# A change to a kernel

A Trainium2 kernel in raw Bass. Each change is traced through the code before it is run; then its result is given, and at the end why.

## The inputs

From the reference program:

~~~python
kernel_name = 'mk_adaln_ffn_d2_seqx_r4_22ac69'
~~~

The reference program's inputs, by name, type and shape:

~~~text
x: float32 [8, 256, 512]
cond_2048: float32 [8, 512]
L0_cond_W_emb: float32 [512, 1024]
L0_cond_b_emb: float32 [1024]
L0_cond_g_norm: float32 [512]
L0_cond_W_qkv: float32 [512, 1536]
L0_cond_g_q: float32 [32]
L0_cond_g_k: float32 [32]
L0_cond_W_out: float32 [512, 512]
L0_ffn_w_up_q: int32 [2048, 512]
L0_ffn_w_up_scale: float32 [2048, 8]
L0_ffn_b_up: float32 [2048]
L0_ffn_w_up_lora_a: float32 [512, 16]
L0_ffn_w_up_lora_b: float32 [16, 2048]
L0_ffn_w_down_q: int32 [512, 2048]
L0_ffn_w_down_scale: float32 [512, 32]
L0_ffn_b_down: float32 [512]
L0_ffn_w_down_lora_a: float32 [2048, 16]
L0_ffn_w_down_lora_b: float32 [16, 512]
L1_cond_coupling: float32 [512, 512]
L1_cond_bias: float32 [512]
L1_ffn_Wr: float32 [512, 8]
L1_ffn_Wg: float32 [8, 512, 352]
L1_ffn_Wu: float32 [8, 512, 352]
L1_ffn_Wd: float32 [8, 352, 512]
L1_ffn_Sg: float32 [512, 1408]
L1_ffn_Su: float32 [512, 1408]
L1_ffn_Sd: float32 [1408, 512]
L1_ffn_Wsg: float32 [512, 1]
~~~

## The kernel

This version passes the check below. Parts that the changes do not touch are left out, as marked.

~~~python
import concourse.bass as bass
from concourse import mybir
from contextlib import ExitStack
F32, F16, BF16, I32 = mybir.dt.float32, mybir.dt.float16, mybir.dt.bfloat16, mybir.dt.int32
ALU = mybir.AluOpType
ACT = mybir.ActivationFunctionType
AX = mybir.AxisListType
P = 128
E1, F1, FS = 8, 352, 1408
LANES = P // E1
TE = F1 // LANES
TS = FS // P
TILES = TE + TS
Q_BITS = 8
B, T, N = 8, 256, 512
NC = N // P
HEADS, DH = 16, 32
HPC = P // DH
H0 = 2048
HC = H0 // P
QBLOCK = 64
R = 16
PIECE = 1024
PIECES = 2 * NC * H0 // PIECE
DT, EPSILON, ALPHA, BETA, CLAMP = 0.01, 0.08, 0.7, 0.8, 20.0
def layer0(nc, dram, xs, wk, w_split):
    ctx = ExitStack()
    with ctx:
        sb = lambda n, s, d=F32: ctx.enter_context(nc.sbuf_tensor(n, s, d))
        sem = lambda n: ctx.enter_context(nc.semaphore(n))
# ... lines 31 to 44 left out
        sq = work[:, 0:1024].rearrange("p (c t) -> p c t", c=NC)
# ... lines 46 to 71 left out
        bank = [ctx.enter_context(nc.psum_tensor(f"l0bank{i}", [P, 512], F32)) for i in range(8)]
# ... lines 73 to 75 left out
        S = {n: sem("l0_" + n) for n in names}
# ... lines 77 to 80 left out
        RELUS = HC // 2
        def ffn_schedule():
            heads, n = [], 4
            for h in range(HEADS):
                k = 2 if h < 12 else 1
                heads.append(list(range(n, n + k)))
                n += k
            assert n == 2 * HC
            return [0, 1], [2, 3], heads
# ... lines 90 to 117 left out
            def load_half(tile, a, reads):
                sp.wait_ge(S["half_read"], reads)
                sp.sem_inc(S["seq"], 1)
                sp.dma_start(half_in[a][:], dram["w_tiles"][bass.ds(tile, 1), :, a * N:(a + 1) * N].rearrange("o p n -> (o p) n")).then_inc(half_loaded[a], 16)
# ... lines 122 to 167 left out
            def link(ins):
                steps[0] += 1
                ins.then_inc(S["gmax"], 1)
                pl.wait_ge(S["gmax"], steps[0])
# ... lines 172 to 205 left out
            def relu(n, j):
                act.wait_ge(S["p_up"], n * RELUS + j + 1)
                for i in range(2):
                    ins = act.activation(hid[:, 2 * j + i, :], D[j % 2][:, i * T:(i + 1) * T], ACT.Relu, bias=b_up[:, 2 * j + i:2 * j + i + 1])
                ins.then_inc(S["a_up"], 1)
# ... lines 211 to 216 left out
                def square(c):
                    act.wait_ge(S["p_qk"], b * NC + c + 1)
                    act.activation(sqh[:, c % 2], G[c % 2][:].rearrange("p (a t) -> p a t", a=2), ACT.Square).then_inc(S["a_sq"], 1)
# ... lines 220 to 304 left out
                def head_norm(c):
                    pe.wait_ge(S["a_sq"], b * NC + c + 1)
                    if c >= 2:
                        pe.wait_ge(S["a_hr"], b * NC + c - 1)
                    mm(Rb[c % 2][:], headones[:], sqh[:, c % 2].rearrange("p a t -> p (a t)"), start=True, stop=True).then_inc(S["p_hr"], 1)
# ... lines 310 to 325 left out
                def scores(h):
                    c, r = h // HPC, DH * (h % HPC)
                    if h == 0:
                        pe.wait_ge(S["d_qk"], b * NC + NC)
                    if h >= 2:
                        pe.wait_ge(S["a_exp"], b * HEADS + h - 1)
                    for qc in range(2):
                        ins = mm(G[h % 2][:, qc * T:(qc + 1) * T], qk[r:r + DH, c, 0, qc * P:(qc + 1) * P], qk[r:r + DH, c, 1, :], start=True, stop=True)
                    ins.then_inc(S["p_s"], 1)
                def transposed(h):
                    pe.wait_ge(S["a_exp"], b * HEADS + h + 1)
                    if h >= 2:
                        pe.wait_ge(S["d_pt"], b * HEADS + h - 1)
                    for kc in range(2):
                        for qc in range(2):
                            ins = nc.tensor.transpose(Rb[h % 2][:, kc * T + qc * P:kc * T + (qc + 1) * P], pr[:, h % 2, qc, kc * P:(kc + 1) * P], ident[:])
                    ins.then_inc(S["p_t"], 1)
                def weighted(h):
                    pe.wait_ge(S["d_pt"], b * HEADS + h + 1)
                    if h == 0:
                        pe.wait_ge(S["a_v"], b * 2 + 2)
                    for qc in range(2):
                        for kc in range(2):
                            ins = mm(Ob[qc][:, h * DH:(h + 1) * DH], prT[:, h % 2, kc, qc * P:(qc + 1) * P], v[:, kc, h * DH:(h + 1) * DH],
                                     start=(kc == 0), stop=(kc == 1))
                    if h == HEADS - 1:
                        ins.then_inc(S["p_pv"], 1)
# ... lines 353 to 390 left out
        def _(dve):
            count = [0]
            def link(ins, at=None):
                count[0] += 1
                ins.then_inc(S["chain"], 1)
                dve.wait_ge(S["chain"], count[0] if at is None else at + count[0])
            dve.wait_ge(S["vec_in"], 48)
            dve.wait_ge(S["mm_ss"], 1)
# ... lines 399 to 404 left out
            KD = 2
            def restore(h):
                u = h % 2
                dmas = [3 if n < PIECES // 2 else 5 for n in range(PIECES)]
                dve.wait_ge(codes_in[u], 16 * sum(dmas[u:h + 1:2]))
                dve.scalar_tensor_tensor(scales[u], codes[u], 7.5, scales[u], ALU.subtract, ALU.mult).then_inc(S["scaled"], 1)
                dve.wait_ge(S["mm_lora"], h + 1)
                dve.wait_ge(S["scaled"], h + 1)
# ... lines 413 to 419 left out
            def second(n, i):
                dve.wait_ge(S["p_dn"], n * 2 + i + 1)
                for c in (2 * i, 2 * i + 1):
                    slot = xv[:, c, bass.ds(n, 1), :].rearrange("p o t -> p (o t)")
                    ins = dve.scalar_tensor_tensor(slot, D[i][:, (c % 2) * T:(c % 2 + 1) * T], bias2[:, c:c + 1], slot, ALU.add, ALU.add)
                ins.then_inc(S["d_x2"], 1)
            def batch(b, ffn):
# ... lines 427 to 438 left out
                def row_max(h):
                    dve.wait_ge(S["p_s"], b * HEADS + h + 1)
                    dve.tensor_reduce(nmax[:, h % 2, :], G[h % 2][:].rearrange("p (a t) -> p a t", a=2), AX.X, ALU.max, negate=True).then_inc(S["d_max"], 1)
                row_max(0)
                for h in range(HEADS):
# ... lines 444 to 465 left out
                for i in range(2):
                    dve.wait_ge(S["p_wo"], b * 2 + i + 1)
                    if i == 0:
                        dve.wait_ge(S["d_ot"], b * 2 + 2)
                    dve.tensor_tensor(x1[:, 2 * i:2 * i + 2, :].rearrange("p a t -> p (a t)"), G[i][:], oT[:, 2 * i:2 * i + 2, :].rearrange("p a t -> p (a t)"), ALU.add).then_inc(S["d_x1"], 1)
                assert count[0] == KD
            batch(0, False)
# ... lines 473 to 476 left out
G = 32
NG = T // G
GT = G * B
W = NC * B
RK = [DT / 2, DT / 2, DT, DT / 6]
SHIFT = 2.0 ** 13
def linear_terms():
    import numpy as np
    q, p, d, q2, q3, q4 = np.eye(6)
    e = EPSILON * BETA
    p2 = p + DT / 2 * e * (q - p)
    p3 = p + DT / 2 * e * (q2 - p2)
    p4 = p + DT * e * (q3 - p3)
    rows = [q + RK[0] * (d - p / BETA), q + RK[1] * (d - p2 / BETA), q + RK[2] * (d - p3 / BETA),
            (-q + q2 + 2 * q3 + q4) / 3 + RK[3] * (d - p4 / BETA),
            (-p + p2 + 2 * p3 + p4) / 3 + RK[3] * e * (q4 - p4)]
    return np.array(rows)
def layer1(nc, dram, xs, wk, w_split, out):
    ctx = ExitStack()
    with ctx:
        sb = lambda n, s, d=F32: ctx.enter_context(nc.sbuf_tensor(n, s, d))
        sem = lambda n: ctx.enter_context(nc.semaphore(n))
        cT = sb("cT", [P, NC, N])
        chi = sb("chi", [P, NC, N], F16)
        clo = sb("clo", [P, NC, N], F16)
        kp = sb("kp", [P, 8])
        b_scan = sb("b_scan1", [P, NC])
        unshift = sb("unshift", [P, NC])
        state = [sb(f"state{s}", [P, W]) for s in range(4)]
        qraw = sb("qraw", [P, W])
        pst = sb("pst", [P, W])
        th = sb("th", [P, NC, 2, B], F16)
        t32 = sb("t32", [P, W])
        sq = sb("sq1", [P, W]); cub = sb("cub", [P, W]); base = sb("base", [P, W]); part = sb("part", [P, W])
        cq, cp, cd = (sb(n, [P, 5, W]) for n in ("coef_q", "coef_p", "coef_d"))
        c2 = sb("coef2", [P, 3, W]); c3 = sb("coef3", [P, 2, W]); c4 = sb("coef4", [P, 2, W])
        A = [sb(f"lin{u}", [P, 5, W]) for u in range(2)]
        md, mp_ = (sb(n, [P, 5, W]) for n in ("from_drive", "from_p"))
        mq = sb("from_q", [P, 4, W])
        ms, ms3, ms4 = (sb(n, [P, r, W]) for n, r in (("from_q2", 3), ("from_q3", 2), ("from_q4", 2)))
        zeros = sb("zeros", [P, 512], BF16)
        trace = sb("trace", [P, NC, G, B])
        qg = sb("qg", [P, NC, GT])
        qh = sb("qh", [P, 2, NC, GT], F16)
# ... lines 521 to 525 left out
        rt = sb("rt", [P, 2, E1 + 1]); top = sb("top", [P, 2, 8]); topi = sb("topi", [P, 2, 8], mybir.dt.uint32); topf = sb("topf", [P, 2, 8])
        ex = sb("ex", [P, 2, E1 + 1]); es = sb("es", [P, 2, 4]); msk = sb("msk", [P, 2, 2, E1]); wide = sb("wide", [P, 2, 2, P])
        neg = sb("neg", [P, 2])
        gates = sb("gates", [P, 2, GT])
        sg = sb("sg", [P, GT]); ha = sb("ha", [P, GT]); hb = sb("hb", [P, GT]); hg = sb("hg", [P, 2, GT])
        oo = sb("oo", [P, NC, G, B])
        pscan = ctx.enter_context(nc.psum_tensor("pscan", [P, NC, 2, B], F32))
        pg = ctx.enter_context(nc.psum_tensor("pg", [P, 512], F32))
        pu = ctx.enter_context(nc.psum_tensor("pu", [P, 512], F32))
        pd = [ctx.enter_context(nc.psum_tensor(f"pd{i}", [P, 512], F32)) for i in range(2)]
        pr_ = ctx.enter_context(nc.psum_tensor("prouter", [P, 512], F32))
        names = ("cin vin eye par mx kps scale_rdy linit coef th_ready t32_ready sq_ready tl_ready ic_ready q_ready clip_ready pclip_ready e_ready "
                 "traced lin_ready copied q_high q_low dchain pchain wg0 wg1 wd0 wd1 up_done dn_done gate_done sg_ready ha_ready hb_ready hid_ready fin out_ready stored "
                 "spseq plseq dveseq rt_mm rt_max rt_exp rt_wide rt_tr gates_ready rchain rachain").split()
        S = {n: sem("l1_" + n) for n in names}
        wsem = [S["wg0"], S["wg1"]]; dsem = [S["wd0"], S["wd1"]]
        block = ctx.enter_context(nc.Block())
        v3 = lambda ap: ap.rearrange("p (c b) -> p c b", b=B)
        xv = xs[:, 0:NC * B * T].rearrange("p (c b t) -> p c b t", c=NC, b=B)
        def drive(t):
            return xs[:, bass.ds(t, NC * B * T)].rearrange("p (c b t) -> p c b t", c=NC, b=B)[:, :, :, 0]
        coefs = linear_terms()
# ... lines 548 to 551 left out
            def group(seg, scan, old):
                if old:
                    last_tile(seg - 1)
                for i in range(2):
                    for u in range(2):
                        step(seg, i, u, G + seg * G + 2 * i + u, scan, True, old)
                with eng.Fori(2, G // 2) as i:
                    for u in range(2):
                        step(seg, i, u, G + seg * G + 2 * i + u, scan, True, old)
# ... lines 561 to 565 left out
        def gate_row(i, u):
            return (i * 3) // 32 if u else (i * 3 - 3) // 32
        @block.sync
        def _(sp):
            sp.dma_start(cT[:], dram["coupling"]).then_inc(S["cin"], 16)
            sp.dma_start(b_scan[:], dram["b_scan"]).then_inc(S["vin"], 16)
            sp.dma_start(wr[:], dram["w_router"]).then_inc(S["vin"], 16)
            sp.dma_start(state[0][:], dram["cond"]).then_inc(S["vin"], 16)
            sp.dma_start(qraw[:], dram["cond"]).then_inc(S["vin"], 16)
            def load_up(tile, slot, done):
                sp.wait_ge(S["up_done"], done)
                sp.sem_inc(S["spseq"], 1)
                sp.dma_start(wgu[:, slot].rearrange("p a h c f -> p (a h c f)"),
                             w_split[bass.ds(tile, 1), :, :].rearrange("o p n -> (o p) n")).then_inc(wsem[slot], 16)
            def load_down(tile, slot, done):
                sp.wait_ge(S["dn_done"], done)
                sp.sem_inc(S["spseq"], 1)
                sp.dma_start(wd[:, slot, :],
                             dram["w_tiles"][bass.ds(tile, 1), :, 2 * N:3 * N].rearrange("o p n -> (o p) n")).then_inc(dsem[slot], 16)
            def store(seg):
                sp.wait_ge(S["out_ready"], seg * NC + NC)
                sp.sem_inc(S["spseq"], 1)
                sp.dma_start(out[:, :, bass.ds(seg * G, G), :], oo[:]).then_inc(S["stored"], 16)
            def group(seg, old):
                done = seg * TILES + 2
# ... lines 591 to 608 left out
        def _(pl):
            pl.memset(ident[:], 0.0).then_inc(S["eye"], 1)
            pl.wait_ge(S["eye"], 1)
            pl.affine_select(out=ident[:], in_=ident[:], compare_op=ALU.not_equal, fill=1.0, base=0,
                             pattern=[[-1, P]], channel_multiplier=1).then_inc(S["eye"], 1)
            for e in range(E1):
                pl.memset(lanes[:, e:e + 1], float(e))
            for r in range(5):
                for tile, col in ((cq, 0), (cp, 1), (cd, 2)):
                    pl.memset(tile[:, r, :], float(coefs[r, col]))
                if r >= 2:
                    pl.memset(c2[:, r - 2, :], float(coefs[r, 3]))
                if r >= 3:
                    pl.memset(c3[:, r - 3, :], float(coefs[r, 4]))
                    pl.memset(c4[:, r - 3, :], float(coefs[r, 5]))
            pl.memset(xs[:, NC * B * T:], 0.0)
            pl.memset(zeros[:], 0.0).then_inc(S["coef"], 1)
            pl.wait_ge(S["mx"], 1)
            pl.partition_all_reduce(kp[:, 1:2], kp[:, 0:1], P, bass.bass_isa.ReduceOp.max).then_inc(S["par"], 1)
            pl.wait_ge(S["coef"], 1)
            rows = lambda ap, n: ap.unsqueeze(1).to_broadcast([P, n, W])
            K = 7
            def next_linear(t, u, k, at, pclips):
                dv = drive(t).unsqueeze(1).to_broadcast([P, 5, NC, B])
                pl.tensor_tensor(md[:].rearrange("p r (c b) -> p r c b", b=B), dv, cd[:].rearrange("p r (c b) -> p r c b", b=B), ALU.mult).then_inc(S["pchain"], 1)
                pl.wait_ge(S["pclip_ready"], pclips)
                pl.tensor_tensor(mp_[:], rows(pst[:], 5), cp[:], ALU.mult).then_inc(S["pchain"], 1)
                pl.wait_ge(S["pchain"], at + k + 2)
                pl.tensor_tensor(A[u][:], md[:], mp_[:], ALU.add).then_inc(S["lin_ready"], 1)
                pl.wait_ge(S["lin_ready"], t + 1)
                pl.sem_inc(S["plseq"], 1)
            next_linear(0, 0, 0, 0, 1)
            def step(seg, i, u, t, scan, tile, old):
                if not scan:
                    return
                at = 2 + t * K
                pl.wait_ge(S["clip_ready"], t + 1)
                pl.tensor_tensor(mq[:], rows(state[0][:], 4), cq[:, 1:5, :], ALU.mult).then_inc(S["pchain"], 1)
                pl.wait_ge(S["pchain"], at + 1)
                pl.tensor_tensor(A[u][:, 1:5, :], A[u][:, 1:5, :], mq[:], ALU.add).then_inc(S["e_ready"], 1)
                pl.wait_ge(S["q_ready"], t * 4 + 2)
                pl.tensor_tensor(ms[:], rows(state[1][:], 3), c2[:], ALU.mult).then_inc(S["pchain"], 1)
                pl.wait_ge(S["e_ready"], t * 3 + 1)
                pl.sem_inc(S["plseq"], 1)
                pl.wait_ge(S["pchain"], at + 2)
                pl.tensor_tensor(A[u][:, 2:5, :], A[u][:, 2:5, :], ms[:], ALU.add).then_inc(S["e_ready"], 1)
                pl.wait_ge(S["q_ready"], t * 4 + 3)
                pl.tensor_tensor(ms3[:], rows(state[2][:], 2), c3[:], ALU.mult).then_inc(S["pchain"], 1)
                pl.wait_ge(S["e_ready"], t * 3 + 2)
                pl.sem_inc(S["plseq"], 1)
                pl.wait_ge(S["pchain"], at + 3)
                pl.tensor_tensor(A[u][:, 3:5, :], A[u][:, 3:5, :], ms3[:], ALU.add).then_inc(S["pchain"], 1)
                pl.wait_ge(S["q_ready"], t * 4 + 4)
                pl.sem_inc(S["plseq"], 1)
                pl.wait_ge(S["pchain"], at + 4)
                pl.tensor_tensor(ms4[:], rows(state[3][:], 2), c4[:], ALU.mult).then_inc(S["pchain"], 1)
                pl.wait_ge(S["pchain"], at + 5)
                pl.tensor_tensor(A[u][:, 3:5, :], A[u][:, 3:5, :], ms4[:], ALU.add).then_inc(S["e_ready"], 1)
                pl.wait_ge(S["e_ready"], t * 3 + 3)
                pl.sem_inc(S["plseq"], 1)
                next_linear(t + 1, 1 - u, 5, at, t + 2)
            walk(pl, step, lambda seg: None)
        @block.scalar
        def _(act):
            act.wait_ge(S["scale_rdy"], 1)
            nc.scalar.preload_act_table_set("exp_and_others")
            def step(seg, i, u, t, scan, tile, old):
                for s in range(4):
                    if scan:
                        src = qraw if s == 0 else state[s]
                        act.wait_ge(S["q_ready"], t * 4 + s + 1)
                        act.activation(th[:, :, 0, :], v3(src[:]), ACT.Tanh).then_inc(S["th_ready"], 1)
                        act.activation(t32[:], src[:], ACT.Tanh).then_inc(S["t32_ready"], 1)
                        if s == 0:
                            act.wait_ge(S["clip_ready"], t + 1)
                        act.activation(sq[:], state[s][:], ACT.Square).then_inc(S["sq_ready"], 1)
                    if tile:
                        at = (i, u, s) if isinstance(i, int) else None
                        if at == (0, 0, 0):
                            act.wait_ge(S["traced"], seg * G + G)
                            act.activation(qg[:], trace[:].rearrange("p c t b -> p c (t b)"), ACT.Copy).then_inc(S["copied"], 1)
                        elif at == (0, 0, 1):
                            act.wait_ge(S["up_done"], seg * TILES + 2)
                            act.activation(qh[:, 0], trace[:].rearrange("p c t b -> p c (t b)"), ACT.Copy, scale=2.0 ** Q_BITS).then_inc(S["q_high"], 1)
                        elif at == (0, 0, 3):
                            act.wait_ge(S["rt_max"], seg + 1)
                            for c in range(2):
                                act.activation(ex[:, c, 0:E1], rt[:, c, 0:E1], ACT.Exp, bias=neg[:, c:c + 1], accum_out=es[:, c, 0:1])
                                ins = act.activation(ex[:, c, E1:E1 + 1], rt[:, c, E1:E1 + 1], ACT.Exp, scale=-1.0)
                            ins.then_inc(S["rt_exp"], 1)
                        if at == (0, 1, 0):
                            silu(seg * TILES)
                        elif s == 2 and (at is None or at[:2] != (0, 0)):
                            silu(seg * TILES + 2 * i + u)
            def silu(n):
                act.wait_ge(S["gate_done"], n + 1)
                act.activation(sg[:], pg[:, 0:GT], ACT.Tanh, scale=wk[:, 3:4]).then_inc(S["sg_ready"], 1)
            walk(act, step, lambda seg: silu(seg * TILES + TILES - 1))
        @block.tensor
        def _(pe):
            mm = nc.tensor.matmul
            pe.wait_ge(S["eye"], 2)
            pe.wait_ge(S["vin"], 64)
            pe.wait_ge(S["scale_rdy"], 1)
            pe.wait_ge(S["coef"], 1)
            pe.sem_inc(S["up_done"], 2)
            pe.sem_inc(S["dn_done"], 2)
            def split_product(dst, slot, a, ks):
                for k in ks:
                    for w, q in ((0, 0), (0, 1), (1, 0)):
                        ins = mm(dst[:, 0:GT], wgu[:, slot, a, w, k, :], qh[:, q, k, :],
                                 start=(k == 0 and w == q), stop=(k == NC - 1 and w == 1))
                return ins
            def gate(slot, n, ks):
                if 0 in ks:
                    pe.wait_ge(wsem[slot], 16 * loads(slot, n))
                    pe.wait_ge(S["ha_ready"], n[0] * TILES + n[1] + 1)
                    pe.wait_ge(S["q_low"], n[0] + 1)
                ins = split_product(pg, slot, 0, ks)
                if NC - 1 in ks:
                    ins.then_inc(S["gate_done"], 1)
            def up(slot, n, ks):
                if 0 in ks:
                    pe.wait_ge(S["hb_ready"], n[0] * TILES + n[1] + 1)
                ins = split_product(pu, slot, 1, ks)
                if NC - 1 in ks:
                    ins.then_inc(S["up_done"], 1)
            def down(slot, seg, j, dloads, ms_):
                if 0 in ms_:
                    pe.wait_ge(S["hid_ready"], seg * TILES + j + 1)
                    pe.wait_ge(dsem[slot], dloads)
                for m in ms_:
                    ins = mm(pd[m // 2][:, (m % 2) * GT:(m % 2 + 1) * GT], wd[:, slot, m * P:(m + 1) * P], hg[:, slot, :],
                             start=False, stop=False, skip_group_check=True)
                if NC - 1 in ms_:
                    ins.then_inc(S["dn_done"], 1)
            def loads(slot, n):
                seg, i = n[0], n[2]
                return seg * (17 if slot == 0 else 16) + i + 1
            def down_loads(u, seg, i):
                return 16 * (seg * 17 + i + 1) if u else 16 * (seg * 16 + i)
            def step(seg, i, u, t, scan, tile, old):
                if tile:
                    n = (seg, 2 * i + u, i)
                    def part(j, ms_):
                        g = seg if j < G // 2 else seg - 1
                        down(j % 2, g, j, down_loads((j + 1) % 2, g, (j + 1) // 2), ms_)
                    slots = [lambda: (down(u, seg, 2 * i + u - 2, None, [3]), gate(u, n, [0, 1])),
                             lambda: (gate(u, n, [2, 3]), up(u, n, [0])),
                             lambda: up(u, n, [1, 2, 3]),
                             lambda: down(1 - u, seg, 2 * i + u - 1, down_loads(u, seg, i), [0, 1, 2])]
                    if isinstance(i, int) and (i, u) == (0, 0):
                        slots = [lambda: (part(TILES - 3, [3]), part(TILES - 2, [0, 1])) if old else None,
                                 lambda: (part(TILES - 2, [2, 3]) if old else None, route(seg)),
                                 lambda: part(TILES - 1, [0, 1, 2]) if old else None,
                                 lambda: (part(TILES - 1, [3]) if old else None, gate(0, n, [0, 1, 2, 3]))]
                    elif isinstance(i, int) and (i, u) == (0, 1):
                        slots = [lambda: up(0, (seg, 0, 0), [0, 1, 2, 3]),
                                 lambda: gate(1, n, [0, 1, 2, 3]),
                                 lambda: (up(1, n, [0, 1, 2, 3]), spread_gates(seg)),
                                 lambda: clear(seg, old)]
                    elif isinstance(i, int) and (i, u) == (1, 0):
                        slots[0] = lambda: (part(0, [0, 1, 2, 3]), gate(0, n, [0, 1]))
                for s in range(4):
                    if scan:
                        pe.wait_ge(S["th_ready"], t * 4 + s + 1)
                        for m in range(NC):
                            for k in range(NC):
                                mm(pscan[:, m, 0, :], clo[:, k, m * P:(m + 1) * P], th[:, k, 0, :], start=(m == 0 and k == 0), stop=False, skip_group_check=True)
                        pe.wait_ge(S["tl_ready"], t * 4 + s + 1)
                        for m in range(NC):
                            for k in range(NC):
                                ins = mm(pscan[:, m].rearrange("p a b -> p (a b)"), chi[:, k, m * P:(m + 1) * P], th[:, k].rearrange("p a b -> p (a b)"),
                                         start=False, stop=(k == NC - 1), skip_group_check=True)
                        ins.then_inc(S["ic_ready"], 1)
                    if tile:
                        slots[s]()
            def route(seg):
                pe.wait_ge(S["copied"], seg + 1)
                for c in range(2):
                    for k in range(NC):
                        ins = mm(pr_[:, 16 * c:16 * c + E1 + 1], qg[:, k, c * P:(c + 1) * P], wr[:, k, :], start=(k == 0), stop=(k == NC - 1))
                ins.then_inc(S["rt_mm"], 1)
            def spread_gates(seg):
                pe.wait_ge(S["rt_wide"], seg + 1)
                for r in range(2):
                    for c in range(2):
                        ins = nc.tensor.transpose(pr_[:, r * GT + c * P:r * GT + (c + 1) * P], wide[:, c, r, :], ident[:])
                ins.then_inc(S["rt_tr"], 1)
            def clear(seg, old):
                if old:
                    pe.wait_ge(S["out_ready"], seg * NC)
                for i in range(2):
                    mm(pd[i][:], zeros[:, 0:P], zeros[:], start=True, stop=False, skip_group_check=True)
            def last_tile(seg):
                n = (seg, TILES - 1, 16)
                gate(0, n, [0, 1, 2, 3])
                up(0, n, [0, 1, 2, 3])
# ... lines 807 to 811 left out
        def _(dve):
            setup = [0]
            def link(ins):
                setup[0] += 1
                ins.then_inc(S["rchain"], 1)
                dve.wait_ge(S["rchain"], setup[0])
            dve.wait_ge(S["cin"], 16)
            dve.tensor_reduce(kp[:, 0:1], cT[:].rearrange("p c n -> p (c n)"), AX.X, ALU.max, apply_absolute_value=True).then_inc(S["mx"], 1)
            dve.wait_ge(S["par"], 1)
            link(dve.tensor_scalar(kp[:, 1:2], kp[:, 1:2], 2.0 ** -100, None, ALU.max))
            ki = kp[:].bitcast(I32)
            link(dve.tensor_scalar(ki[:, 2:3], ki[:, 1:2], 0x7F800000, None, ALU.bitwise_and))
            link(dve.reciprocal(kp[:, 3:4], kp[:, 2:3]))
            link(dve.tensor_scalar(kp[:, 3:4], kp[:, 3:4], SHIFT, None, ALU.mult))
            for s in range(4):
                link(dve.tensor_scalar(kp[:, 4 + s:5 + s], kp[:, 2:3], RK[s] / SHIFT, None, ALU.mult))
            link(dve.tensor_scalar(chi[:], cT[:], kp[:, 3:4], None, ALU.mult))
            link(dve.scalar_tensor_tensor(clo[:], cT[:], kp[:, 3:4], chi[:], ALU.mult, ALU.subtract))
            dve.wait_ge(S["vin"], 64)
            link(dve.tensor_scalar(unshift[:], b_scan[:], -1.0, ALPHA / BETA, ALU.mult, ALU.add))
            dve.tensor_scalar(pst[:], state[0][:], BETA, ALPHA, ALU.mult, ALU.subtract).then_inc(S["pclip_ready"], 1)
            link(dve.tensor_scalar(wk[:, 3:4], wk[:, 1:2], 0.5, None, ALU.mult))
            dve.sem_inc(S["scale_rdy"], 1)
            dve.sem_inc(S["q_ready"], 1)
            dve.sem_inc(S["clip_ready"], 1)
            dve.sem_inc(S["ha_ready"], 1)
            dve.sem_inc(S["hb_ready"], 1)
            dve.sem_inc(S["stored"], 16)
            K = 13
            router = []
            def step(seg, i, u, t, scan, tile, old):
                k = [0]
                def chain(ins, wait=True):
                    k[0] += 1
                    ins.then_inc(S["dchain"], 1)
                    if wait:
                        dve.wait_ge(S["dchain"], t * K + k[0])
# ... lines 849 to 852 left out
                for s in range(4):
# ... lines 854 to 881 left out
                            late.append(lambda: act_gate(seg * TILES + n))
                    if scan:
                        nxt = state[s + 1] if s < 3 else qraw
                        dve.wait_ge(S["t32_ready"], t * 4 + s + 1)
                        dve.tensor_tensor(th[:, :, 1, :], v3(t32[:]), th[:, :, 0, :], ALU.subtract).then_inc(S["tl_ready"], 1)
                        dve.wait_ge(S["sq_ready"], t * 4 + s + 1)
                        chain(dve.scalar_tensor_tensor(cub[:], sq[:], -3.0, state[s][:], ALU.add, ALU.mult), False)
                        for work in gap:
                            work()
                        dve.wait_ge(S["dchain"], t * K + k[0])
                        if s == 0:
                            chain(dve.scalar_tensor_tensor(base[:], cub[:], -RK[s] / 3, state[0][:], ALU.mult, ALU.add))
                            dve.wait_ge(S["lin_ready"], t + 1)
                            chain(dve.tensor_tensor(base[:], base[:], A[u][:, 0, :], ALU.add), False)
                        else:
                            dve.wait_ge(S["e_ready"], t * 3 + s)
                            chain(dve.scalar_tensor_tensor(base[:], cub[:], -RK[s] / 3, A[u][:, s, :], ALU.mult, ALU.add), False)
                        if s == 3:
                            dve.tensor_scalar(pst[:], A[u][:, 4, :], BETA * CLAMP - ALPHA, -BETA * CLAMP - ALPHA, ALU.min, ALU.max).then_inc(S["pclip_ready"], 1)
                        for work in idle:
                            work()
                        dve.wait_ge(S["dchain"], t * K + k[0])
                        dve.wait_ge(S["ic_ready"], t * 4 + s + 1)
                        chain(dve.scalar_tensor_tensor(v3(part[:]), pscan[:, :, 1, :], kp[:, 4 + s:5 + s], v3(base[:]), ALU.mult, ALU.add))
                        dve.scalar_tensor_tensor(v3(nxt[:]), pscan[:, :, 0, :], kp[:, 4 + s:5 + s], v3(part[:]), ALU.mult, ALU.add).then_inc(S["q_ready"], 1)
                        if s == 3:
                            dve.wait_ge(S["q_ready"], t * 4 + 5)
                            dve.tensor_scalar(state[0][:], qraw[:], CLAMP, -CLAMP, ALU.min, ALU.max).then_inc(S["clip_ready"], 1)
                            if at == (0, 0):
                                dve.wait_ge(S["copied"], seg + 1)
                                dve.wait_ge(S["q_high"], seg + 1)
                            dve.tensor_scalar(trace[:, :, bass.ds(2 * i + u, 1), :].rearrange("p c o b -> p c (o b)"), v3(qraw[:]), CLAMP, -CLAMP, ALU.min, ALU.max).then_inc(S["traced"], 1)
                    else:
                        for work in gap + idle:
                            work()
                    for work in late:
                        work()
            def act_gate(n, at_once=False):
                if at_once:
                    dve.wait_ge(S["hb_ready"], n + 1)
                dve.wait_ge(S["sg_ready"], n + 1)
                dve.scalar_tensor_tensor(ha[:], sg[:], 1.0, pg[:, 0:GT], ALU.add, ALU.mult).then_inc(S["ha_ready"], 1)
            def hidden_up(seg, j, at_once=False):
                n = seg * TILES + j
                if at_once and not (isinstance(n, int) and n == 0):
                    dve.wait_ge(S["hid_ready"], n)
                dve.wait_ge(S["up_done"], n + 3)
                dve.wait_ge(S["ha_ready"], n + 2)
                dve.scalar_tensor_tensor(hb[:], pu[:, 0:GT], wk[:, 1:2], ha[:], ALU.mult, ALU.mult).then_inc(S["hb_ready"], 1)
            def hidden_gate(seg, j, slot, row):
                n = seg * TILES + j
                dve.wait_ge(S["hb_ready"], n + 2)
                dve.wait_ge(S["dn_done"], n + 2 if isinstance(j, int) and j == 0 else n + 1)
                g = gates[:, bass.ds(row, 1), :].rearrange("p o t -> p (o t)") if not isinstance(row, int) else gates[:, row, :]
                dve.scalar_tensor_tensor(hg[:, slot, :], hb[:], wk[:, 1:2], g, ALU.mult, ALU.mult).then_inc(S["hid_ready"], 1)
            def low_parts(seg):
                dve.wait_ge(S["q_high"], seg + 1)
                dve.scalar_tensor_tensor(qh[:, 1], trace[:].rearrange("p c t b -> p c (t b)"), 2.0 ** Q_BITS, qh[:, 0], ALU.mult, ALU.subtract).then_inc(S["q_low"], 1)
            def sums(seg, c):
                dve.wait_ge(S["dn_done"], seg * TILES + TILES + 2)
                dve.wait_ge(S["stored"], 16 * seg + 16)
                dve.scalar_tensor_tensor(oo[:, c], pd[c // 2][:, (c % 2) * GT:(c % 2 + 1) * GT].rearrange("p (t b) -> p t b", b=B), unshift[:, c:c + 1],
                                         xv[:, c, :, bass.ds(seg * G, G)].rearrange("p b t -> p t b"), ALU.add, ALU.add).then_inc(S["out_ready"], 1)
            RL = 10
            def route(seg):
                k = [0]
                base_ = setup[0]
                def chain(ins, wait=True):
                    k[0] += 1
                    ins.then_inc(S["rchain"], 1)
                    if wait:
                        dve.wait_ge(S["rchain"], base_ + seg * RL + k[0])
                def largest():
                    dve.wait_ge(S["rt_mm"], seg + 1)
                    chain(dve.tensor_copy(rt[:], pr_[:, 0:32].rearrange("p (c e) -> p c e", c=2)[:, :, 0:E1 + 1]))
                    dve.sem_inc(S["dveseq"], 1)
                    for c in range(2):
                        ins = dve.max(top[:, c, :], rt[:, c, 0:E1])
                    chain(ins)
                    dve.sem_inc(S["dveseq"], 1)
                    for c in range(2):
                        dve.max_index(topi[:, c, :], top[:, c, :], rt[:, c, 0:E1])
                    dve.tensor_scalar(neg[:], top[:, :, 0:1].rearrange("p c o -> p (c o)"), -1.0, None, ALU.mult).then_inc(S["rt_max"], 1)
                def chosen():
                    dve.wait_ge(S["rt_max"], seg + 1)
                    chain(dve.tensor_copy(topf[:], topi[:]))
                    for c in range(2):
                        ins = dve.tensor_scalar(msk[:, c, 0, :], lanes[:], topf[:, c, 0:1], None, ALU.is_equal)
                    chain(ins)
                    for c in range(2):
                        ins = dve.scalar_tensor_tensor(msk[:, c, 1, :], lanes[:], topf[:, c, 1:2], msk[:, c, 0, :], ALU.is_equal, ALU.add)
                    chain(ins)
                def weights():
                    dve.wait_ge(S["rt_exp"], seg + 1)
                    chain(dve.tensor_scalar(es[:, :, 1:2], es[:, :, 0:1], 2.0, None, ALU.mult), False)
                    chain(dve.tensor_scalar(es[:, :, 2:3], ex[:, :, E1:E1 + 1], 1.0, 2.0, ALU.add, ALU.mult))
                    chain(dve.reciprocal(es[:, :, 1:3], es[:, :, 1:3]))
                    for c in range(2):
                        ins = dve.scalar_tensor_tensor(msk[:, c, 0, :], msk[:, c, 1, :], es[:, c, 1:2], ex[:, c, 0:E1], ALU.mult, ALU.mult)
                    chain(ins)
                def widened():
                    for c in range(2):
                        dve.tensor_copy(wide[:, c, 0, :].rearrange("p (e r) -> p e r", r=LANES), msk[:, c, 0, :].unsqueeze(2).to_broadcast([P, E1, LANES]))
                        ins = dve.tensor_copy(wide[:, c, 1, :], es[:, c, 2:3].to_broadcast([P, P]))
                    ins.then_inc(S["rt_wide"], 1)
                def spread():
                    dve.wait_ge(S["rt_tr"], seg + 1)
                    chain(dve.tensor_copy(gates[:].rearrange("p a t -> p (a t)"), pr_[:]))
                    dve.sem_inc(S["dveseq"], 1)
                    assert k[0] == RL, k
                return [largest, chosen, weights, widened, spread]
            def last_tile(seg):
                hidden_up(seg, TILES - 2)
                hidden_gate(seg, TILES - 2, 1, 1)
                act_gate(seg * TILES + TILES - 1)
# ... lines 997 to 1001 left out
def build(nc, dram, out):
    w_split = nc.dram_tensor("w_split", (TILES, P, 4 * N), F16, kind="Internal").ap()
    with nc.sbuf_tensor("xs", [P, NC * B * T + T], F32) as xs, nc.sbuf_tensor("wk", [P, 4], F32) as wk:
        layer0(nc, dram, xs, wk, w_split)
        layer1(nc, dram, xs, wk, w_split, out)
def arranged(inputs, np):
    g = lambda n: np.asarray(inputs[n])
    rows = lambda a: a.reshape(a.shape[0] // P, P, *a.shape[1:])
    part = lambda a: np.moveaxis(rows(a), 0, 1)
    up_q, dn_q = g("L0_ffn_w_up_q").T, g("L0_ffn_w_down_q").T
    a = {
# ... lines 1013 to 1017 left out
        "vecs": np.concatenate([part(g("cond_2048").T).reshape(P, NC * B), part(g("L0_cond_b_emb")), part(g("L0_cond_g_norm")),
                                part(g("L0_ffn_b_up")), np.tile(g("L0_cond_g_q"), HPC)[:, None], np.tile(g("L0_cond_g_k"), HPC)[:, None]], 1),
        "b_dn": part(g("L0_ffn_b_down")), "b_scan": part(g("L1_cond_bias")),
    }
    def columns(e, s):
        mixed = g(e).reshape(E1, N, TE, LANES).transpose(2, 1, 0, 3).reshape(TE, NC, P, P)
        shared = g(s).reshape(NC, P, TS, P).transpose(2, 0, 1, 3)
        return np.concatenate([mixed, shared], 0).transpose(0, 2, 1, 3).reshape(TILES, P, N)
# ... lines 1026 to 1031 left out
def kernel(**inputs):
# ... lines 1033 to 1038 left out
    for name, a in arranged(inputs, _np).items():
        arrays[f"in_{name}"] = a
        dram[name] = nc.dram_tensor(f"in_{name}", a.shape, _mybir.dt.from_np(a.dtype), kind="ExternalInput").ap()
    out = nc.dram_tensor("out", (P, NC, T, B), _mybir.dt.float32, kind="ExternalOutput").ap()
# ... lines 1043 to 1046 left out
~~~

## The check

Each version is built for the chip and then run in the instruction-level simulator with its race detector on. The run must end, and the outputs must be finite and agree with the reference within bounds. A version can fail by a data race, a semaphore race, a deadlock, NaN or inf, wrong values, a read of memory that it has not written, or a refusal by the build. The simulator fills memory that was never written with NaN and refuses most reads of bytes that still belong to an earlier tile.

## Change 1, to the kernel above

~~~diff
--- before.py
+++ after.py
@@ -499,7 +499,7 @@
         cT = sb("cT", [P, NC, N])
         chi = sb("chi", [P, NC, N], F16)
         clo = sb("clo", [P, NC, N], F16)
-        kp = sb("kp", [P, 8])
+        kp = sb("kp", [P, 12])
         b_scan = sb("b_scan1", [P, NC])
         unshift = sb("unshift", [P, NC])
         state = [sb(f"state{s}", [P, W]) for s in range(4)]
@@ -507,7 +507,7 @@
         pst = sb("pst", [P, W])
         th = sb("th", [P, NC, 2, B], F16)
         t32 = sb("t32", [P, W])
-        sq = sb("sq1", [P, W]); cub = sb("cub", [P, W]); base = sb("base", [P, W]); part = sb("part", [P, W])
+        sq = sb("sq1", [P, W]); cub = sb("cub", [P, W])
         cq, cp, cd = (sb(n, [P, 5, W]) for n in ("coef_q", "coef_p", "coef_d"))
         c2 = sb("coef2", [P, 3, W]); c3 = sb("coef3", [P, 2, W]); c4 = sb("coef4", [P, 2, W])
         A = [sb(f"lin{u}", [P, 5, W]) for u in range(2)]
@@ -529,7 +529,7 @@
         gates = sb("gates", [P, 2, GT])
         sg = sb("sg", [P, GT]); ha = sb("ha", [P, GT]); hb = sb("hb", [P, GT]); hg = sb("hg", [P, 2, GT])
         oo = sb("oo", [P, NC, G, B])
-        pscan = ctx.enter_context(nc.psum_tensor("pscan", [P, NC, 2, B], F32))
+        pscan = ctx.enter_context(nc.psum_tensor("pscan", [P, 2, 512 // W, W], F32))
         pg = ctx.enter_context(nc.psum_tensor("pg", [P, 512], F32))
         pu = ctx.enter_context(nc.psum_tensor("pu", [P, 512], F32))
         pd = [ctx.enter_context(nc.psum_tensor(f"pd{i}", [P, 512], F32)) for i in range(2)]
@@ -614,13 +614,15 @@
             for e in range(E1):
                 pl.memset(lanes[:, e:e + 1], float(e))
             for r in range(5):
-                for tile, col in ((cq, 0), (cp, 1), (cd, 2)):
-                    pl.memset(tile[:, r, :], float(coefs[r, col]))
+                unit = RK[r] if r < 4 else 1.0
+                pl.memset(cq[:, r, :], float(coefs[r, 0] * RK[3] / unit))
+                for tile, col in ((cp, 1), (cd, 2)):
+                    pl.memset(tile[:, r, :], float(coefs[r, col] / unit))
                 if r >= 2:
-                    pl.memset(c2[:, r - 2, :], float(coefs[r, 3]))
+                    pl.memset(c2[:, r - 2, :], float(coefs[r, 3] * RK[0] / unit))
                 if r >= 3:
-                    pl.memset(c3[:, r - 3, :], float(coefs[r, 4]))
-                    pl.memset(c4[:, r - 3, :], float(coefs[r, 5]))
+                    pl.memset(c3[:, r - 3, :], float(coefs[r, 4] * RK[1] / unit))
+                    pl.memset(c4[:, r - 3, :], float(coefs[r, 5] * RK[2] / unit))
             pl.memset(xs[:, NC * B * T:], 0.0)
             pl.memset(zeros[:], 0.0).then_inc(S["coef"], 1)
             pl.wait_ge(S["mx"], 1)
@@ -637,6 +639,7 @@
                 pl.tensor_tensor(A[u][:], md[:], mp_[:], ALU.add).then_inc(S["lin_ready"], 1)
                 pl.wait_ge(S["lin_ready"], t + 1)
                 pl.sem_inc(S["plseq"], 1)
+            pl.wait_ge(S["scale_rdy"], 1)
             next_linear(0, 0, 0, 0, 1)
             def step(seg, i, u, t, scan, tile, old):
                 if not scan:
@@ -677,19 +680,20 @@
                     if scan:
                         src = qraw if s == 0 else state[s]
                         act.wait_ge(S["q_ready"], t * 4 + s + 1)
-                        act.activation(th[:, :, 0, :], v3(src[:]), ACT.Tanh).then_inc(S["th_ready"], 1)
-                        act.activation(t32[:], src[:], ACT.Tanh).then_inc(S["t32_ready"], 1)
+                        unit = kp[:, 7:8] if s == 0 else kp[:, 3 + s:4 + s]
+                        act.activation(th[:, :, 0, :], v3(src[:]), ACT.Tanh, scale=unit).then_inc(S["th_ready"], 1)
+                        act.activation(t32[:], src[:], ACT.Tanh, scale=unit).then_inc(S["t32_ready"], 1)
                         if s == 0:
                             act.wait_ge(S["clip_ready"], t + 1)
-                        act.activation(sq[:], state[s][:], ACT.Square).then_inc(S["sq_ready"], 1)
+                        act.activation(sq[:], state[s][:], ACT.Square, scale=unit).then_inc(S["sq_ready"], 1)
                     if tile:
                         at = (i, u, s) if isinstance(i, int) else None
                         if at == (0, 0, 0):
                             act.wait_ge(S["traced"], seg * G + G)
-                            act.activation(qg[:], trace[:].rearrange("p c t b -> p c (t b)"), ACT.Copy).then_inc(S["copied"], 1)
+                            act.activation(qg[:], trace[:].rearrange("p c t b -> p c (t b)"), ACT.Identity, scale=kp[:, 7:8]).then_inc(S["copied"], 1)
                         elif at == (0, 0, 1):
                             act.wait_ge(S["up_done"], seg * TILES + 2)
-                            act.activation(qh[:, 0], trace[:].rearrange("p c t b -> p c (t b)"), ACT.Copy, scale=2.0 ** Q_BITS).then_inc(S["q_high"], 1)
+                            act.activation(qh[:, 0], trace[:].rearrange("p c t b -> p c (t b)"), ACT.Identity, scale=kp[:, 10:11]).then_inc(S["q_high"], 1)
                         elif at == (0, 0, 3):
                             act.wait_ge(S["rt_max"], seg + 1)
                             for c in range(2):
@@ -774,11 +778,11 @@
                         pe.wait_ge(S["th_ready"], t * 4 + s + 1)
                         for m in range(NC):
                             for k in range(NC):
-                                mm(pscan[:, m, 0, :], clo[:, k, m * P:(m + 1) * P], th[:, k, 0, :], start=(m == 0 and k == 0), stop=False, skip_group_check=True)
+                                mm(pscan[:, 0, 0, m * B:(m + 1) * B], clo[:, k, m * P:(m + 1) * P], th[:, k, 0, :], start=(m == 0 and k == 0), stop=False, skip_group_check=True)
                         pe.wait_ge(S["tl_ready"], t * 4 + s + 1)
                         for m in range(NC):
                             for k in range(NC):
-                                ins = mm(pscan[:, m].rearrange("p a b -> p (a b)"), chi[:, k, m * P:(m + 1) * P], th[:, k].rearrange("p a b -> p (a b)"),
+                                ins = mm(pscan[:, 0, 0:2, m * B:(m + 1) * B], chi[:, k, m * P:(m + 1) * P], th[:, k],
                                          start=False, stop=(k == NC - 1), skip_group_check=True)
                         ins.then_inc(S["ic_ready"], 1)
                     if tile:
@@ -818,18 +822,31 @@
             dve.wait_ge(S["cin"], 16)
             dve.tensor_reduce(kp[:, 0:1], cT[:].rearrange("p c n -> p (c n)"), AX.X, ALU.max, apply_absolute_value=True).then_inc(S["mx"], 1)
             dve.wait_ge(S["par"], 1)
-            link(dve.tensor_scalar(kp[:, 1:2], kp[:, 1:2], 2.0 ** -100, None, ALU.max))
+            link(dve.tensor_scalar(kp[:, 1:2], kp[:, 1:2], 2.0 ** -60, None, ALU.max))
             ki = kp[:].bitcast(I32)
             link(dve.tensor_scalar(ki[:, 2:3], ki[:, 1:2], 0x7F800000, None, ALU.bitwise_and))
             link(dve.reciprocal(kp[:, 3:4], kp[:, 2:3]))
             link(dve.tensor_scalar(kp[:, 3:4], kp[:, 3:4], SHIFT, None, ALU.mult))
             for s in range(4):
                 link(dve.tensor_scalar(kp[:, 4 + s:5 + s], kp[:, 2:3], RK[s] / SHIFT, None, ALU.mult))
+            link(dve.tensor_scalar(kp[:, 8:9], kp[:, 3:4], CLAMP / RK[3], None, ALU.mult))
+            link(dve.tensor_scalar(kp[:, 9:10], kp[:, 3:4], -CLAMP / RK[3], None, ALU.mult))
+            link(dve.tensor_scalar(kp[:, 10:11], kp[:, 7:8], 2.0 ** Q_BITS, None, ALU.mult))
+            link(dve.tensor_scalar(kp[:, 11:12], kp[:, 2:3], 1 / SHIFT, None, ALU.mult))
             link(dve.tensor_scalar(chi[:], cT[:], kp[:, 3:4], None, ALU.mult))
             link(dve.scalar_tensor_tensor(clo[:], cT[:], kp[:, 3:4], chi[:], ALU.mult, ALU.subtract))
+            dve.wait_ge(S["coef"], 1)
+            for tile in (cp, cd):
+                link(dve.tensor_scalar(tile[:, 0:4, :], tile[:, 0:4, :], kp[:, 3:4], None, ALU.mult))
+            for tile, row in ((cq, 4), (c2, 2), (c3, 1), (c4, 1)):
+                link(dve.tensor_scalar(tile[:, row, :], tile[:, row, :], kp[:, 11:12], None, ALU.mult))
             dve.wait_ge(S["vin"], 64)
             link(dve.tensor_scalar(unshift[:], b_scan[:], -1.0, ALPHA / BETA, ALU.mult, ALU.add))
-            dve.tensor_scalar(pst[:], state[0][:], BETA, ALPHA, ALU.mult, ALU.subtract).then_inc(S["pclip_ready"], 1)
+            link(dve.memset(pscan[:, 1, 1, :], 0.0))
+            link(dve.tensor_scalar(pst[:], state[0][:], BETA, ALPHA, ALU.mult, ALU.subtract))
+            for q in (state[0], qraw):
+                link(dve.tensor_scalar(q[:], q[:], kp[:, 3:4], 1 / RK[3], ALU.mult, ALU.mult))
+            dve.sem_inc(S["pclip_ready"], 1)
             link(dve.tensor_scalar(wk[:, 3:4], wk[:, 1:2], 0.5, None, ALU.mult))
             dve.sem_inc(S["scale_rdy"], 1)
             dve.sem_inc(S["q_ready"], 1)
@@ -837,7 +854,7 @@
             dve.sem_inc(S["ha_ready"], 1)
             dve.sem_inc(S["hb_ready"], 1)
             dve.sem_inc(S["stored"], 16)
-            K = 13
+            K = 8
             router = []
             def step(seg, i, u, t, scan, tile, old):
                 k = [0]
@@ -885,32 +902,29 @@
                         dve.wait_ge(S["t32_ready"], t * 4 + s + 1)
                         dve.tensor_tensor(th[:, :, 1, :], v3(t32[:]), th[:, :, 0, :], ALU.subtract).then_inc(S["tl_ready"], 1)
                         dve.wait_ge(S["sq_ready"], t * 4 + s + 1)
-                        chain(dve.scalar_tensor_tensor(cub[:], sq[:], -3.0, state[s][:], ALU.add, ALU.mult), False)
+                        chain(dve.scalar_tensor_tensor(cub[:], sq[:], -3.0 - 3 / RK[0] if s == 0 else -3.0, state[s][:], ALU.add, ALU.mult), False)
                         for work in gap:
                             work()
                         dve.wait_ge(S["dchain"], t * K + k[0])
                         if s == 0:
-                            chain(dve.scalar_tensor_tensor(base[:], cub[:], -RK[s] / 3, state[0][:], ALU.mult, ALU.add))
                             dve.wait_ge(S["lin_ready"], t + 1)
-                            chain(dve.tensor_tensor(base[:], base[:], A[u][:, 0, :], ALU.add), False)
                         else:
                             dve.wait_ge(S["e_ready"], t * 3 + s)
-                            chain(dve.scalar_tensor_tensor(base[:], cub[:], -RK[s] / 3, A[u][:, s, :], ALU.mult, ALU.add), False)
+                        chain(dve.scalar_tensor_tensor(pscan[:, 1, 0, :], cub[:], -RK[s - 1] / 3, A[u][:, s, :], ALU.mult, ALU.add), False)
                         if s == 3:
                             dve.tensor_scalar(pst[:], A[u][:, 4, :], BETA * CLAMP - ALPHA, -BETA * CLAMP - ALPHA, ALU.min, ALU.max).then_inc(S["pclip_ready"], 1)
                         for work in idle:
                             work()
                         dve.wait_ge(S["dchain"], t * K + k[0])
                         dve.wait_ge(S["ic_ready"], t * 4 + s + 1)
-                        chain(dve.scalar_tensor_tensor(v3(part[:]), pscan[:, :, 1, :], kp[:, 4 + s:5 + s], v3(base[:]), ALU.mult, ALU.add))
-                        dve.scalar_tensor_tensor(v3(nxt[:]), pscan[:, :, 0, :], kp[:, 4 + s:5 + s], v3(part[:]), ALU.mult, ALU.add).then_inc(S["q_ready"], 1)
+                        dve.tensor_reduce(nxt[:], pscan[:, :, 0:2, :].rearrange("p a s w -> p w a s"), AX.XY, ALU.add).then_inc(S["q_ready"], 1)
                         if s == 3:
                             dve.wait_ge(S["q_ready"], t * 4 + 5)
-                            dve.tensor_scalar(state[0][:], qraw[:], CLAMP, -CLAMP, ALU.min, ALU.max).then_inc(S["clip_ready"], 1)
+                            dve.tensor_scalar(state[0][:], qraw[:], kp[:, 8:9], kp[:, 9:10], ALU.min, ALU.max).then_inc(S["clip_ready"], 1)
                             if at == (0, 0):
                                 dve.wait_ge(S["copied"], seg + 1)
                                 dve.wait_ge(S["q_high"], seg + 1)
-                            dve.tensor_scalar(trace[:, :, bass.ds(2 * i + u, 1), :].rearrange("p c o b -> p c (o b)"), v3(qraw[:]), CLAMP, -CLAMP, ALU.min, ALU.max).then_inc(S["traced"], 1)
+                            dve.tensor_scalar(trace[:, :, bass.ds(2 * i + u, 1), :].rearrange("p c o b -> p c (o b)"), v3(qraw[:]), kp[:, 8:9], kp[:, 9:10], ALU.min, ALU.max).then_inc(S["traced"], 1)
                     else:
                         for work in gap + idle:
                             work()
@@ -936,7 +950,7 @@
                 dve.scalar_tensor_tensor(hg[:, slot, :], hb[:], wk[:, 1:2], g, ALU.mult, ALU.mult).then_inc(S["hid_ready"], 1)
             def low_parts(seg):
                 dve.wait_ge(S["q_high"], seg + 1)
-                dve.scalar_tensor_tensor(qh[:, 1], trace[:].rearrange("p c t b -> p c (t b)"), 2.0 ** Q_BITS, qh[:, 0], ALU.mult, ALU.subtract).then_inc(S["q_low"], 1)
+                dve.scalar_tensor_tensor(qh[:, 1], trace[:].rearrange("p c t b -> p c (t b)"), kp[:, 10:11], qh[:, 0], ALU.mult, ALU.subtract).then_inc(S["q_low"], 1)
             def sums(seg, c):
                 dve.wait_ge(S["dn_done"], seg * TILES + TILES + 2)
                 dve.wait_ge(S["stored"], 16 * seg + 16)
~~~

### Trace

1. Hunks in order.
- `kp` grows from 8 to 12 columns; `base` and `part` are dropped.
- `pscan` becomes `[P, 2, 16, 32]` fp32 (W = 32): two PSUM banks instead of one.
- Pool memsets of `cq, cp, cd, c2, c3, c4` get rescaled constants.
- Pool gains `wait_ge(scale_rdy, 1)` before the first `next_linear`.
- ACT: Tanh and Square take `scale=unit` from `kp[:, 4:8]`; the `qg` and `qh[:, 0]` copies become Identity with pointer scales.
- PE: `clo` matmuls write `pscan[:, 0, 0, m*B:(m+1)*B]`, `chi` matmuls write `pscan[:, 0, 0:2, m*B:(m+1)*B]`.
- DVE setup: new `kp[:, 8:12]`, wait on `coef`, in-place scaling of the coefficient tiles, memset of `pscan[:, 1, 1, :]`, scaling of `state[0]` and `qraw`, `pclip_ready` now by `sem_inc`.
- `K` 13 to 8.
- DVE step: one write to `pscan[:, 1, 0, :]`, one `tensor_reduce` into `nxt`, clamps by `kp[:, 8:10]`.
- `low_parts` uses `kp[:, 10:11]`.

2. PSUM space and layout. `pscan` 2 banks, `pg`, `pu`, `pd[0]`, `pd[1]`, `prouter` one each: 7 of 8. Index a steps 16·32·4 = 2048 bytes, so a = 0 is the PE bank and a = 1 the DVE bank. The `chi` output covers columns m·8..m·8+7 and 32+m·8..32+m·8+7, 16 columns inside bank 0, matching the moving operand `th[:, k]` of shape [P, 2, 8].

3. Accumulation bits. Only m = 0, k = 0 of `clo` has `start=True`. The Trainium skill, PSUM — Partial Sum Buffer, states that this clears the bits of that bank only, and that later matmuls overwrite where the bit is clear. Row 0, m = 1..3: first write overwrites, the rest add. Row 1: the first `chi` matmul for each m overwrites, while it adds on row 0. Bank 1 is never written by PE. The reduce reads (a, s) = (0,0), (0,1) from PE, (1,0) from the step write and (1,1) from the setup memset, so all four are written before the first read.

4. Bank conflicts. Does PE write bank 0 while the reduce reads it? The reduce of stage s follows `wait_ge(ic_ready, t*4+s+1)`. The next PE write follows `th_ready ≥ t*4+s+2`, which ACT raises after `q_ready ≥ t*4+s+2`, and that increment sits on the reduce itself. For t = 0: setup gives `q_ready` = 1, reduces give 2, 3, 4, 5. Bank 1 is touched by DVE alone. Its write is read after `wait_ge(dchain, t*K + k[0])`, and the next write follows `t32_ready`, which ACT raises only after the previous reduce completed. Closed.

5. `dchain` count. Before: s = 0 chained cub, base, base, part (4); s = 1..3 chained three each (9); total 13, equal to the old K. Now two per stage, 8. At t = 0 the waits are 1, 2, … 8; at t = 1 they are 9..16; at t = 255, 2041..2048. The old total of 13 leaves no room for a chain in the left-out lines of `step`, which are not guessed at further.

6. Removed waits. The removed `chain` calls guarded `base` and `part` only. `cub` is still written with an increment and read after the `dchain` wait. It is rewritten after `t32_ready`, past the reduce that followed its reader's completion. `cub` still reads `state[s]` after `sq_ready`, which implies `q_ready` or `clip_ready`. The reduce at s = 3 overwrites `qraw`, whose ACT readers from s = 0 completed (`t32_ready`, and `th_ready` through `ic_ready`).

7. Setup order between Pool and DVE. DVE scales the tiles after `wait_ge(coef, 1)`, an increment that hangs on the last memset, `zeros`. The Trainium skill, GPSIMD Engine Reference, calls consecutive Pool instructions no barrier between cores, but each core handles its own 16 partitions of every instruction in turn and completion needs all eight cores. So the completion of the `zeros` memset covers the earlier memsets. Pool reads `cd`, `cp` only after `scale_rdy`, which DVE raises after every `link` has waited. Cycle? Pool raises `coef`, waits `mx`, raises `par`, then waits `scale_rdy`; DVE raises `mx`, waits `par`, `coef`, `vin`. No cycle.

8. `pclip_ready` by `sem_inc`. A sequencer increment is no completion signal alone, but it follows `link` waits on the `pst` write and both scalings. The `pst` write reads `state[0]` and is linked before `state[0]` is scaled, so `pst` is in true units. The count is 1 after setup, as `next_linear(0, 0, 0, 0, 1)` needs. `route` takes `base_ = setup[0]`, which follows the added links provided `route` is called after setup, and it is defined after it.

9. Units. Let k = `kp[:, 2]`, σ = SHIFT/k = `kp[:, 3]`, u_s = RK[s]/σ = `kp[:, 4+s]`. PSUM holds σ·C·tanh. Stage s should give nxt = q_next/u_s = σCt + base/u_s. So `state[1..3]` are in u_0..u_2 and `qraw`, `state[0]` in u_3. ACT uses `kp[:, 7]` for s = 0 and `kp[:, 3+s]` = u_{s-1} otherwise: correct. The initial scaling σ/RK[3] = 1/u_3, and the clamps `kp[:, 8:10]` = ±CLAMP/u_3. `qg` uses u_3 and `kp[:, 10]` = u_3·2^8.

10. Coefficients. Rows 0..3 need A/u_r. `cp`, `cd`: coef/RK[r]·σ, correct, with row 4 left true. `cq` multiplies q/u_3: coef·u_3/u_r = coef·RK[3]/RK[r]. Row 4 needs coef·RK[3]/σ, and `kp[:, 11]` = 1/σ supplies it. `c2` (rows 2..4, true row at index 2) uses RK[0]; `c3`, `c4` (index 1) use RK[1], RK[2]. All match.

11. Cubic term. For s ≥ 1: −RK[s]/3·(q²−3)q/u_s = −(σ/3)(q²−3)q, and `cub` = (q²−3)q/u_{s-1}, so the factor is −RK[s−1]/3, as written. For s = 0, `RK[-1]` = RK[3], matching u_3. Target: q/u_0 − (σ/3)(q²−3)q = −(σ/3)·q·(q² − 3 − 3/RK[0]), which is the new constant. Folding q² ≤ 400 against 603 in fp32 costs about 1e-7 relative on q per stage, the size of ordinary fp32 rounding. The floor 2^-60 keeps σ ≤ 2^73, far from overflow.

12. Legality. The bank 1 write and memset are fp32 into PSUM from DVE. The reduce has one PSUM input with four dims; its a step is one bank, and the Trainium skill, SBUF — State Buffer, records a 2 KiB later step landing in the next bank of the same partition. The tensor row here is 4 KiB, so the step stays inside it. The two pointer scalars share fp32. On a strided three-dim matmul output the same PSUM notes say only that it is slower and sets bits on addressed columns. All new `kp` columns are written before `scale_rdy`, which ACT waits on first.

13. Forecast. No fault follows from the printed lines. The riskiest new access is the two-bank `tensor_reduce` on `pscan`, closed by `wait_ge(dchain, …)`, `wait_ge(ic_ready, t*4+s+1)` and the setup memset of `pscan[:, 1, 1, :]`. Residual risk lies in a build refusal of the new operand forms, then in rounding drift over 256 steps. The version should pass.

Verdict before the run: it passes the check (chance of passing: 77 in 100).

### Result

The version passed the check.

## Why change 1 passed

A near version failed with a data race:

~~~text
PsumBankConflict: PSUM bank conflict (core 0): DVE WRITE(pscan) and the earlier PE WRITE(pscan) both use PSUM bank 0, partitions 0-31, and nothing orders them: the earlier instruction is PE instruction #2976 and engine DVE is only synchronized with PE instructions through #2944.
Prior Instruction I-3879 :  PE Matmult out=[dt.float32@pscan_set+24:[[96, 128], [32, 2], [1, 8]]] in=[dt.float16@th_set+48:[[64, 128], [1, 16]], dt.float16@chi_set+1920:[[2048, 128], [1, 128]]] start_tensor_calc=False stop_tensor_calc=True tile_size=(128, 128) tile_position=(0, 0)  update:S[l1_ic_ready]++1
[cut]
~~~

From that version to this one (the hunks that bear on the fault; 2 others are left out):

~~~diff
--- before.py
+++ after.py
@@ -530,5 +530,5 @@
         sg = sb("sg", [P, GT]); ha = sb("ha", [P, GT]); hb = sb("hb", [P, GT]); hg = sb("hg", [P, 2, GT])
         oo = sb("oo", [P, NC, G, B])
-        pscan = ctx.enter_context(nc.psum_tensor("pscan", [P, 3, NC, B], F32))
+        pscan = ctx.enter_context(nc.psum_tensor("pscan", [P, 2, 512 // W, W], F32))
         pg = ctx.enter_context(nc.psum_tensor("pg", [P, 512], F32))
         pu = ctx.enter_context(nc.psum_tensor("pu", [P, 512], F32))
@@ -779,9 +779,9 @@
                         for m in range(NC):
                             for k in range(NC):
-                                mm(pscan[:, 0, m, :], clo[:, k, m * P:(m + 1) * P], th[:, k, 0, :], start=(m == 0 and k == 0), stop=False, skip_group_check=True)
+                                mm(pscan[:, 0, 0, m * B:(m + 1) * B], clo[:, k, m * P:(m + 1) * P], th[:, k, 0, :], start=(m == 0 and k == 0), stop=False, skip_group_check=True)
                         pe.wait_ge(S["tl_ready"], t * 4 + s + 1)
                         for m in range(NC):
                             for k in range(NC):
-                                ins = mm(pscan[:, 0:2, m, :], chi[:, k, m * P:(m + 1) * P], th[:, k],
+                                ins = mm(pscan[:, 0, 0:2, m * B:(m + 1) * B], chi[:, k, m * P:(m + 1) * P], th[:, k],
                                          start=False, stop=(k == NC - 1), skip_group_check=True)
                         ins.then_inc(S["ic_ready"], 1)
@@ -910,5 +911,5 @@
                         else:
                             dve.wait_ge(S["e_ready"], t * 3 + s)
-                        chain(dve.scalar_tensor_tensor(pscan[:, 2], v3(cub[:]), -RK[s - 1] / 3, v3(A[u][:, s, :]), ALU.mult, ALU.add), False)
+                        chain(dve.scalar_tensor_tensor(pscan[:, 1, 0, :], cub[:], -RK[s - 1] / 3, A[u][:, s, :], ALU.mult, ALU.add), False)
                         if s == 3:
                             dve.tensor_scalar(pst[:], A[u][:, 4, :], BETA * CLAMP - ALPHA, -BETA * CLAMP - ALPHA, ALU.min, ALU.max).then_inc(S["pclip_ready"], 1)
~~~

The riskiest place is the new DVE write into PSUM, `scalar_tensor_tensor(pscan[:, 1, 0, :], cub[:], ...)`. It is issued before `dve.wait_ge(S["ic_ready"], t * 4 + s + 1)`, so nothing orders it against that stage's `chi` matmuls. The shape keeps it right: `pscan` is `[P, 2, 512 // W, W]`, index a steps 16·32·4 = 2048 bytes, so PE writes one bank and DVE writes the next.

The rule is in the Trainium skill, PSUM — Partial Sum Buffer: two engines on one bank and quadrant collide even at disjoint columns, and a colliding VectorE write is mostly dropped. The message applies the same rule.

The near version had `[P, 3, NC, B]`: 96 fp32, 384 bytes, one bank, the row of 96 in the message. I-3879 is the last `chi` matmul (offset 24 = 3·8, `update:S[l1_ic_ready]++1`). The DVE write is not printed; it is likely `pscan[:, 2]`, that version's only DVE write to `pscan` in the diff. The original kernel touched `pscan` from DVE only by reads after `ic_ready`.

The two-bank reduce also reads `pscan[:, 1, 1, :]`, zeroed by the linked setup memset; omitting it is not run. The pass settles nothing about the chip.

The trace in hindsight. The forecast was right. Steps 2 and 4 decided it: the 2048-byte step puts the DVE write in a bank PE never writes. The trace did not state that this write precedes the `ic_ready` wait, which is why the split is needed. Step 3 covered the memset. Recounts hold: 7 banks, 13 and 8 chains, 2041..2048, 603, 2^73. Step 5 inferred from the old total of 13 that the left-out lines of `step` add no chain; step 8 assumed where `route` is called, in left-out lines. The result settles the doubts of step 13: build refusal, and, for the simulator only, drift over 256 steps.

To carry over. When a change adds a VectorE write into a PSUM tensor that matmuls also write, compute the byte offset of each region and confirm either a different bank or quadrant, or an order both ways, such as a wait before the write that covers the earlier matmuls and a wait that holds the next matmuls until the write has completed; disjoint columns are not enough. Where a reduce then spans both banks, check that every slice it reads has a writer.
